# A change to a kernel

A Trainium2 kernel in raw Bass. Each change is traced through the code before it is run; then its result is given, and at the end why.

## The inputs

The reference program's inputs, by name, type and shape:

~~~text
x: float32 [4, 256, 256]
ctx_2048: float32 [4, 256, 256]
L0_ffn_router_weight: float32 [16, 256]
L0_ffn_router_bias: float32 [16]
L0_ffn_gate_up_proj: float32 [16, 256, 512]
L0_ffn_gate_up_proj_bias: float32 [16, 512]
L0_ffn_down_proj: float32 [16, 256, 256]
L0_ffn_down_proj_bias: float32 [16, 256]
~~~

## The kernel

This version passes the check below. Parts that the changes do not touch are left out, as marked.

~~~python
import math
from contextlib import ExitStack
import concourse.bass as bass
from concourse import mybir
F32 = mybir.dt.float32
F32R = mybir.dt.float32r
BF16 = mybir.dt.bfloat16
F16 = mybir.dt.float16
U32 = mybir.dt.uint32
I32 = mybir.dt.int32
ALU = mybir.AluOpType
ACT = mybir.ActivationFunctionType
AX = mybir.AxisListType
P = 128
# ... lines 15 to 18 left out
TOP_K = 4
WARM_UP = 36
def xattn_moe(nc, x, ctx_in, w_router, b_router, w_gu, b_gu, w_dn, b_dn, score_dram, out):
    B, S, D = x.shape
    E = w_router.shape[0]
    H = 16
    HD = D // H
    PAIRS = H // 2
    T = B * S
    NT = T // P
    TB = S // P
    KD = D // P
    F = w_dn.shape[1]
    FD = F // P
    SC = 1.0 / HD ** 0.5
    ST = 64
    UNITS = 6
    W = KD * 2 * F + FD * D
    NB = T * TOP_K // P + E - 1
    NB_PAD = NB + NB % 2
# ... lines 39 to 48 stand in the diff
        def sem(name):
            return es.enter_context(nc.semaphore(name))
        ps = es.enter_context(nc.psum_tensor("ps", [P, 8, 512], F32))
        SCORE, WORK, PVB = (0, 1, 2, 3), (4, 5, 6), 7
        ident = sb("ident", [P, P])
# ... lines 54 to 61 stand in the diff
        row_0 = sb("row_0", [P, 1])
        row_f = sb("row_f", [P, 1])
        row_thr = sb("row_thr", [P, 1])
# ... lines 65 to 73 stand in the diff
        prob = w_all[:, 6:10, :].rearrange("p e (a n) -> p (e a) n", n=512)
        stacks = w_all[:, 10:16, :].rearrange("p e n -> p (e n)")
# ... lines 76 to 83 stand in the diff
        y = y_ext[:, :, 0:D]
# ... lines 85 to 88 left out
        one_f = small[:, TB:TB + 1]
# ... lines 90 to 97 stand in the diff
        o_t = sb("o_t", [P, 4, S])
        r_den = sb("r_den", [P, TB, H])
        attn = sb("attn", [P, TB, D])
        y_hi = sb("y_hi", [P, KD, 2, S], F32R)
        y_lo = sb("y_lo", [P, KD, 2, S], F32R)
# ... lines 103 to 110 stand in the diff
        idx_f = sb("idx_f", [P, NT, TOP_K])
# ... lines 112 to 119 left out
        rank_i = sb("rank_i", [P, NT * TOP_K], I32)
        low_i = sb("low_i", [P, NT * TOP_K], I32)
# ... lines 122 to 127 stand in the diff
        live_b = sb("live_b", [P, 1], BF16)
        live_f = sb("live_f", [P, 1])
# ... lines 130 to 136 stand in the diff
        gate = v_flat[:, 0:2 * F].rearrange("p (r f) -> p r f", r=2)
        sig = v_flat[:, 2 * F:4 * F].rearrange("p (r f) -> p r f", r=2)
        up = v_flat[:, 4 * F:6 * F].rearrange("p (r f) -> p r f", r=2)
        glu = v_flat[:, 6 * F:8 * F].rearrange("p (r f) -> p r f", r=2)
        o_flat = o_t.rearrange("p g s -> p (g s)")
# ... lines 142 to 156 stand in the diff
        w_last = sem("w_last")
# ... lines 158 to 174 left out
        st_full = sem("st_full")
        exp_done = sem("exp_done")
        sel_done = sem("sel_done")
        pv_done = sem("pv_done")
# ... lines 179 to 192 stand in the diff
        b_rows_full = sem("b_rows_full")
        b_rows_ready = sem("b_rows_ready")
# ... lines 195 to 199 left out
        y_out = sem("y_out")
# ... lines 201 to 206 stand in the diff
        act_hot_ready = sem("act_hot_ready")
# ... lines 208 to 212 left out
        slots_full = sem("slots_full")
# ... lines 214 to 220 stand in the diff
        gu_done = sem("gu_done")
        g_ready = sem("g_ready")
        u_ready = sem("u_ready")
# ... lines 224 to 226 left out
        ht_full = sem("ht_full")
# ... lines 228 to 235 stand in the diff
        out_dma = sem("out_dma")
        def fwait(eng, s, n):
            if not isinstance(n, int) or n > 0:
                eng.wait_ge(s, n)
# ... lines 240 to 264 left out
        first = (("T", (0, 1, 2, 3, 4, 5)), ("X", (0, 1)), ("T", (6,)), ("X", (2, 3)), ("T", (7,)),
                 ("X", (4, 5, 6, 7, 8, 9, 10, 11)), ("M", (0,)))
# ... lines 267 to 270 left out
        PARTS = [(0, NT // 2), (NT // 2, NT - TB), (NT - TB, NT)]
# ... lines 272 to 284 left out
        slot_of = {u: i for i, u in enumerate(uses)}
        def by_act(n):
            return t_use(n)[2] == 1 or n == 0
        emptied = []
        n_act = n_dve = 0
        for kind, b, n in uses:
# ... lines 291 to 301 left out
        bank_of, before = [], []
# ... lines 303 to 326 left out
        def queries_out(eng, b, n):
            t, half, _ = t_use(n)
            u = ("T", b, n)
            eng.wait_ge(work_full, slot_of[u] + 1)
            if b >= 2:
                eng.wait_ge(st_full, 2 * UNITS * (b - 1))
            dst = q_t[:, b % 2, 4 * half:4 * half + 4, t * P:(t + 1) * P]
            src = ps[:, work_bank(u), :].rearrange("p (a q) -> p a q", a=4)
            if by_act(n):
# ... lines 336 to 341 stand in the diff
        block = es.enter_context(nc.Block())
        @block.sync
        def _(sp):
            def load_weights(e, done):
                sp.dma_start(w_all[:, e, 0:KD * 2 * F].rearrange("p (k n) -> p k n", k=KD),
                             w_gu[e].rearrange("(k p) n -> p k n", p=P)).then_inc(done, 16)
                sp.dma_start(w_all[:, e, KD * 2 * F:W].rearrange("p (k n) -> p k n", k=FD),
                             w_dn[e].rearrange("(k p) n -> p k n", p=P)).then_inc(done, 16)
# ... lines 350 to 357 left out
            sp.dma_start(b_down[0:E, :], b_dn[:, :]).then_inc(b_down_in, 16)
            load_weights(0, w_early)
            load_weights(1, w_early)
            for b in range(B):
                for half in range(2):
                    sp.wait_ge(*emptied[slot_of[("M", b, half)]])
                    for s in range(2):
# ... lines 365 to 433 stand in the diff
        def _(pool):
            done = [0]
            def step(ins):
                done[0] += 1
                ins.then_inc(pool_step, 1)
            def settle():
                pool.wait_ge(pool_step, done[0])
# ... lines 441 to 466 left out
            def values(b):
# ... lines 468 to 470 left out
                for t in range(TB):
                    pool.tensor_scalar(v_aug[:, b % 2, t, :, 0:HD],
                                       ctx_tok[:, TB * b + t, :].rearrange("p (h d) -> p h d", h=H),
                                       1.0, 1.0, ALU.mult, ALU.mult).then_inc(v_ready, 1)
            def select(u):
# ... lines 476 to 478 left out
                pool.affine_select(out=blk, in_=blk, compare_op=ALU.is_ge, fill=0.0, base=0,
                                   pattern=[[0, n], [1, P]], channel_multiplier=-1).then_inc(sel_done, 1)
# ... lines 481 to 505 stand in the diff
                pool.wait_ge(mask_ready, part + 1)
# ... lines 507 to 509 left out
            def hot_blocks(part, pairs):
# ... lines 511 to 517 stand in the diff
            stack_pads(1)
# ... lines 519 to 523 left out
            pool.affine_select(out=ident_b[:, :], in_=ident_b[:, :], compare_op=ALU.not_equal, fill=1.0, base=0,
                               pattern=[[-1, P]], channel_multiplier=1).then_inc(consts, 1)
            pool.affine_select(out=mask_diag[:, :, :], in_=mask_diag[:, :, :], compare_op=ALU.is_ge, fill=NEG,
                               base=0, pattern=[[0, 4], [-1, P]], channel_multiplier=1).then_inc(consts, 1)
# ... lines 528 to 532 left out
                        ).then_inc(v_pads, 1)
# ... lines 534 to 540 stand in the diff
                if kind == "S":
                    u = 2 * UNITS * b + 2 * n
# ... lines 543 to 558 left out
            def gather(i):
# ... lines 560 to 584 stand in the diff
                          ).then_inc(ctx_dma[0], 16)
            def stack_high(b):
                par = b % 2
                if b >= 2:
                    act.wait_ge(work_full, slot_of[("T", b - 2, 7)] + 1)
# ... lines 590 to 648 left out
            def scores_turned(part):
# ... lines 650 to 653 left out
                act.activation(score_t[0:E, lo % 4:lo % 4 + hi - lo, :], ps[0:E, PVB, 0:(hi - lo) * P]
# ... lines 655 to 668 stand in the diff
                                   scale=-1.0).then_inc(dist_ready, 1)
                chunks[0] += 1
                act.wait_ge(dist_ready, 4 * chunks[0])
                act.activation(table[:, first:first + 4, :], low_dist[:, :, :], ACT.Relu, bias=peak,
                               scale=scale).then_inc(act_hot_ready, 1)
# ... lines 674 to 680 stand in the diff
# ... lines 681 to 692 left out
# ... lines 693 to 698 stand in the diff
                fwait(act, gu_done, i - 2)
                act.activation(x_t[:, i % 3, :, :], ps[:, 2 + i % 2, 0:D].rearrange("p (k n) -> p k n", k=KD),
                               ACT.Copy).then_inc(xt_ready, 1)
            def sigmoid(i):
                act.wait_ge(g_ready, i + 1)
                fwait(act, glu_ready, i - 1)
                act.activation(sig[:, i % 2, :], gate[:, i % 2, :], ACT.Sigmoid, scale=ALPHA).then_inc(sig_ready, 1)
            def h_turned(i):
                act.wait_ge(ht_full, i + 1)
                fwait(act, dn_done, i - 1)
                act.activation(hid_t[:, i % 2, :, :], ps[:, 4 + i % 2, 0:F].rearrange("p (k n) -> p k n", k=FD),
# ... lines 710 to 723 stand in the diff
                if i < NB:
# ... lines 725 to 727 left out
                if 1 <= i <= NB:
# ... lines 729 to 734 stand in the diff
            def step(ins):
                done[0] += 1
                ins.then_inc(dve_step, 1)
            def settle():
                dve.wait_ge(dve_step, done[0])
# ... lines 740 to 799 left out
            def tokens_low(b):
                u = ("Y", b, 0)
                dve.wait_ge(yhi_ready, b + 1)
                dve.tensor_tensor(y_lo[:, :, b % 2, :], ps[:, work_bank(u), :].rearrange("p (k s) -> p k s", k=KD),
                                  y_hi[:, :, b % 2, :].bitcast(F32), ALU.subtract).then_inc(work_dve, 1)
            def small_weights():
                dve.wait_ge(small_t, 1)
                wr_ps = ps[:, 7, 0:KD * E].rearrange("p (k e) -> p k e", k=KD)
                step(dve.tensor_copy(wr_t[:, :, 0:E], wr_ps))
                settle()
# ... lines 810 to 840 stand in the diff
                t = slice(lo, hi)
# ... lines 842 to 844 left out
                dve.wait_ge(work_full, slot_of[u] + 1)
# ... lines 846 to 887 left out
            def places(part):
# ... lines 889 to 896 left out
                dve.tensor_tensor(picked[:, tk, :].rearrange("p (t k) e -> p t k e", k=TOP_K),
                                  onehot[:, tk, :].rearrange("p (t k) e -> p t k e", k=TOP_K),
                                  ranks.unsqueeze(2).to_broadcast([P, m, TOP_K, E]), ALU.mult).then_inc(work_dve, 1)
                dve.wait_ge(*emptied[slot_of[u]])
# ... lines 901 to 903 left out
                step(dve.tensor_scalar(low_i[:, tk], rank_i[:, tk], P - 1, None, ALU.bitwise_and))
                settle()
# ... lines 906 to 911 stand in the diff
                    dve.wait_ge(work_full, slot_of[("T", B - 1, 7)] + 1)
# ... lines 913 to 916 left out
            def hot_highs(part, pairs):
# ... lines 918 to 924 stand in the diff
                step(dve.tensor_scalar(live_f[:, :], ps[:, 3, 0:1], row_thr[:, :], None, ALU.is_gt))
                settle()
                dve.tensor_copy(live_b[:, :], live_f[:, :]).then_inc(live_ready, 1)
            def picks():
                dve.wait_ge(place_full, 1)
                settle()
                step(dve.tensor_copy(row_0[:, :], ps[:, 3, 8:9]))
# ... lines 932 to 944 stand in the diff
# ... lines 945 to 954 left out
            for kind, b, n in steps:
                if kind == "T" and t_use(n)[2] == 0:
                    if not by_act(n):
# ... lines 958 to 967 stand in the diff
# ... lines 968 to 1006 left out
# ... lines 1007 to 1012 stand in the diff
                fwait(dve, glu_ready, i - 1)
                dve.tensor_scalar(gate[:, i % 2, :], ps[:, i % 2, 0:2 * F:2], LIMIT, None, ALU.min
                                  ).then_inc(g_ready, 1)
            def up_out(i):
                fwait(dve, h_ready, i - 1)
                dve.tensor_scalar(up[:, i % 2, :], ps[:, i % 2, 1:2 * F:2], LIMIT, -LIMIT, ALU.min, ALU.max
                                  ).then_inc(u_ready, 1)
# ... lines 1020 to 1024 left out
            def hidden(i):
                dve.wait_ge(u_ready, i + 1)
                dve.wait_ge(glu_ready, i + 1)
                fwait(dve, ht_full, i - 1)
                dve.scalar_tensor_tensor(hid[:, i % 2, :], up[:, i % 2, :], 1.0, glu[:, i % 2, :], ALU.add, ALU.mult
                                         ).then_inc(h_ready, 1)
# ... lines 1031 to 1041 stand in the diff
                gate_out(i)
# ... lines 1043 to 1045 left out
                if i == NS - HOTS - 1:
# ... lines 1047 to 1060 stand in the diff
        def _(pe):
            def claim(use):
                i = slot_of[use]
                if before[i] is not None:
                    pe.wait_ge(*emptied[before[i]])
# ... lines 1066 to 1175 left out
            def router_logits(part, i):
                lo, hi = PARTS[part]
                if i == lo:
                    claim(("L", part, 0))
                    pe.wait_ge(*emptied[slot_of[("Y", (hi - 1) // TB, 0)]])
                mm = logits_of(part, i)
                if i == hi - 1:
                    mm.then_inc(work_full, 1)
            def ranks(part):
                lo, hi = PARTS[part]
# ... lines 1186 to 1192 stand in the diff
                    at = max(t + 1, lo)
                    mm = pe.matmul(ps[:, bank, (at - lo) * E:(hi - lo) * E].rearrange("p (t e) -> p t e", e=E), ones_b[:, :],
                                   mask[:, t, :].unsqueeze(1).to_broadcast([P, hi - at, E]),
                                   start=False, stop=True, skip_group_check=True)
                mm.then_inc(work_full, 1)
            def counts():
                pe.wait_ge(mask_rep_ready, len(PARTS))
                pe.wait_ge(exp_done, 2 * UNITS * B)
                for t in range(NT):
                    mm = pe.matmul(ps[:, 3, 0:1], mask_rep[:, t, :, :].rearrange("p e j -> p (e j)"), ones_b[:, 0:1],
# ... lines 1203 to 1207 left out
            def slots(part):
# ... lines 1209 to 1214 left out
                if part == 0:
                    pe.wait_ge(exp_done, 2 * UNITS * B)
                for j in pairs_of(part):
                    mm = pe.matmul(ps[:, 2, 0:P], vblk_hot[:, j, :], low_hot[:, j, :], start=(j == 0),
                                   stop=(j == NT * TOP_K - 1))
                if part == len(PARTS) - 1:
                    mm.then_inc(slots_full, 1)
# ... lines 1222 to 1229 stand in the diff
            pe.wait_ge(consts, 1)
# ... lines 1231 to 1267 left out
            def down_rows(b):
                pe.wait_ge(score_t_ready, max(b, 1))
# ... lines 1270 to 1280 stand in the diff
            down_rows(1)
# ... lines 1282 to 1295 left out
            def x_turn(i):
                pe.wait_ge(x_got[i % XG], 16 * (i // XG + 1))
                fwait(pe, xt_ready, i - 1)
                for k in range(KD):
                    tr = pe.transpose(ps[:, 2 + i % 2, k * P:(k + 1) * P], xg[:, i % XG, k * P:(k + 1) * P], ident[:, :])
# ... lines 1301 to 1307 stand in the diff
                if i == 10:
                    pe.wait_ge(w_late, 4 * 32)
# ... lines 1310 to 1326 stand in the diff
                fwait(pe, ht_ready, i - 1)
# ... lines 1328 to 1341 left out
            def last_sum(i):
                k = i - NS
                pe.wait_ge(o_ready, i + 1)
                if k == 0:
                    pe.wait_ge(row_hot_ready, LAST * NT)
                    pe.wait_ge(xt_ready, NB)
# ... lines 1348 to 1358 stand in the diff
                if i < NB:
# ... lines 1360 to 1372 left out
def kernel(**inputs):
# ... lines 1374 to 1379 left out
    for name in _INS:
        a = _np.ascontiguousarray(inputs[name])
        arrays[f"in_{name}_dram"] = a
        args.append(nc.dram_tensor(f"in_{name}_dram", a.shape, _mybir.dt.from_np(a.dtype), kind="ExternalInput").ap())
# ... lines 1384 to 1389 left out
~~~

## The check

Each version is built for the chip and then run in the instruction-level simulator with its race detector on. The run must end, and the outputs must be finite and agree with the reference within bounds. A version can fail by a data race, a semaphore race, a deadlock, NaN or inf, wrong values, a read of memory that it has not written, or a refusal by the build. The simulator fills memory that was never written with NaN and refuses most reads of bytes that still belong to an earlier tile.

## Change 1, to the kernel above

~~~diff
--- before.py
+++ after.py
@@ -39,10 +39,11 @@
     XG = 6
     LAST = 3
     NS = NB - LAST
-    ST_RING, P_RING = 4, 12
+    ST_RING, P_RING, O_RING = 4, 12, 4
+    HALF = T * TOP_K // 2
     assert (B, TB, KD, FD, E, P * 8) == (4, 2, 2, 2, 16, T)
-    y_dram = nc.dram_tensor("y_rows", (T + P, D + E), F32, kind="Internal").ap()
-    acc = [nc.dram_tensor(f"acc_rows{j}", (T + P, D), F32, kind="Internal").ap() for j in range(2)]
+    y_dram = nc.dram_tensor("y_rows", (T, D + E), F32, kind="Internal").ap()
+    pair_dram = nc.dram_tensor("pair_rows", (2 * HALF + 1 + P * NB_PAD, D), F32, kind="Internal").ap()
     with ExitStack() as es:
         def sb(name, shape, dt=F32):
             return es.enter_context(nc.sbuf_tensor(name, shape, dt))
@@ -54,8 +55,7 @@
         ident_b = sb("ident_b", [P, P], BF16)
         mask_diag = sb("mask_diag", [P, 4, P], BF16)
         iota_c = sb("iota_c", [P, P])
-        tok_id = sb("tok_id", [P, NT])
-        pad_id = sb("pad_id", [P, 1])
+        pad_id = sb("pad_id", [P, NB_PAD])
         row_i = sb("row_i", [P, 1], I32)
         row_e = sb("row_e", [P, 1], I32)
         row_j = sb("row_j", [P, 1], I32)
@@ -65,9 +65,10 @@
         expert_of = sb("expert_of", [P, P], F32R)
         before_b = sb("before_b", [P, P], BF16)
         ones_b = sb("ones_b", [P, P], BF16)
-        sel_e = sb("sel_e", [P, E], BF16)
+        pair_v = sb("pair_v", [P, NT * TOP_K])
+        pair_k = sb("pair_k", [P, NT * TOP_K])
         iota_h = sb("iota_h", [P, P], F16)
-        zeros = sb("zeros", [P, D + E])
+        zeros = sb("zeros", [P, D])
         b_down = sb("b_down", [P, D])
         score_t = sb("score_t", [P, NT // 2, P])
         w_all = sb("w_all", [P, E, W])
@@ -76,8 +77,6 @@
         half_st = 2 * TB * H * ST
         q_stack = stacks[:, 0:half_st].rearrange("p (a t h c) -> p a t h c", a=2, t=TB, h=H).bitcast(F32R)
         k_stack = stacks[:, half_st:2 * half_st].rearrange("p (a t h c) -> p a t h c", a=2, t=TB, h=H).bitcast(F32R)
-        raw_b = w_all[:, 5, 0:2 * F]
-        mid_b = w_all[:, 5, 2 * F:4 * F]
         x_tok = sb("x_tok", [P, NT, D])
         ctx_tok = sb("ctx_tok", [P, NT, D])
         y_ext = sb("y_ext", [P, NT, D + E])
@@ -90,8 +89,6 @@
         var_eps = sb("var_eps", [P, 2, NT])
         rstd = sb("rstd", [P, 2, NT])
         q_norm = sb("q_norm", [P, 2, TB, D])
-        q_t = sb("q_t", [P, 2, PAIRS, S], F32R)
-        k_t = sb("k_t", [P, 2, PAIRS, S], F32R)
         v_aug = sb("v_aug", [P, 2, TB, H, 32])
         neg_max = sb("neg_max", [P, 2, TB, 2, 2, 4])
         max_t = stacks[0:PAIRS, 2 * half_st:E * W - 10 * W].rearrange("p (a h s) -> p a h s", a=2, h=2).bitcast(F32R)
@@ -103,8 +100,6 @@
         wr_sb = w_all[0:E, 4, 0:D]
         br_sb = sb("br_sb", [P, E])
         wr_t = sb("wr_t", [P, KD, 2 * E], F32R)
-        bias_w = sb("bias_w", [P, 2 * F], BF16)
-        bias_1 = sb("bias_1", [P, 2 * F], BF16)
         logits = sb("logits", [P, NT, E])
         top8 = sb("top8", [P, NT, 8])
         idx8 = sb("idx8", [P, NT, 8], U32)
@@ -122,6 +117,7 @@
         high_i = sb("high_i", [P, NT * TOP_K], I32)
         low_f = sb("low_f", [P, NT * TOP_K])
         vblk_f = sb("vblk_f", [P, NT * TOP_K])
+        vblk_g = sb("vblk_g", [P, NT * TOP_K])
         low_hot = stacks[:, 4 * W:4 * W + NT * TOP_K * P // 2].bitcast(F16).rearrange("p (j n) -> p j n", n=P)
         vblk_hot = sb("vblk_hot", [P, NT * TOP_K, P], F16)
         low_dist = mask_diag.rearrange("p a n -> p (a n)").bitcast(F16).rearrange("p (a n) -> p a n", n=P)
@@ -130,7 +126,11 @@
         pick = sb("pick", [P, NB_PAD], F32R)
         slots_t = sb("slots_t", [P, P], F32R)
         pad_f = sb("pad_f", [P, NB_PAD])
-        slot_tok = sb("slot_tok", [P, NB_PAD], U32)
+        late_f = sb("late_f", [P, NB_PAD])
+        pair_i = sb("pair_i", [P, NB_PAD], I32)
+        tile_i = sb("tile_i", [P, NB_PAD], I32)
+        slot_tok = sb("slot_tok", [P, NB_PAD], I32)
+        slot_row = sb("slot_row", [P, NB_PAD], I32)
         block_e = sb("block_e", [P, NB_PAD], I32)
         xg = ctx_tok.rearrange("p t d -> p (t d)")[:, 0:XG * (D + E)].rearrange("p (r n) -> p r n", r=XG)
         v_flat = v_aug.rearrange("p a t h c -> p (a t h c)")
@@ -142,15 +142,21 @@
         hid = o_flat[:, 0:2 * F].rearrange("p (r f) -> p r f", r=2)
         hid_t = o_flat[:, 2 * F:4 * F].rearrange("p (r k n) -> p r k n", r=2, k=FD)
         x_t = q_norm.rearrange("p a t d -> p (a t d)")[:, 0:3 * D].rearrange("p (r k n) -> p r k n", r=3, k=KD)
-        o_sb = x_tok[:, 0:3, :]
-        parts = [y_ext.rearrange("p t d -> p (t d)")[:, 0:NT * D].rearrange("p (t d) -> p t d", t=NT),
-                 vblk_hot.rearrange("p j n -> p (j n)").bitcast(F32).rearrange("p (t d) -> p t d", t=NT)]
-        row_hot = q_t.rearrange("p a b s -> p (a b s)")[:, 0:LAST * T].rearrange("p (l t n) -> p l t n", l=LAST, t=NT)
+        y_flat = y_ext.rearrange("p t d -> p (t d)")
+        o_sb = y_flat[:, 0:O_RING * D].rearrange("p (r d) -> p r d", r=O_RING)
+        planes = w_all[:, 0:6, :].rearrange("p e n -> p (e n)")[:, 0:NT * TOP_K * D].rearrange("p (t k d) -> p t k d", t=NT, k=TOP_K)
+        hot_flat = vblk_hot.rearrange("p j n -> p (j n)").bitcast(F32)
+        row_hot = [hot_flat[:, 0:T].rearrange("p (t n) -> p t n", t=NT), hot_flat[:, T:2 * T].rearrange("p (t n) -> p t n", t=NT),
+                   y_flat[:, O_RING * D:O_RING * D + T].rearrange("p (t n) -> p t n", t=NT)]
         last_tok = sb("last_tok", [P, LAST])
+        with nc.sbuf_tensor("qk_t", [P, 2, 2, PAIRS, S], F32R) as qk_t:
+            q_t, k_t = qk_t[:, :, 0, :, :], qk_t[:, :, 1, :, :]
+        bias_all = sb("bias_all", [P, E, 2 * F])
         x_in = [sem(f"x_in{b}") for b in range(B)]
         ctx_dma = [sem(f"ctx_in{b}") for b in range(B)]
         small_in = sem("small_in")
-        bias_in = sem("bias_in")
+        bias_in = [sem(f"bias_in{j}") for j in range(2)]
+        bias_put = sem("bias_put")
         w_early = sem("w_early")
         w_mid = sem("w_mid")
         w_late = sem("w_late")
@@ -179,14 +185,11 @@
         o_evac = sem("o_evac")
         y_ready = sem("y_ready")
         yhi_ready = sem("yhi_ready")
-        raw_b_zero = sem("raw_b_zero")
         ffn_consts = sem("ffn_consts")
         tables_ready = sem("tables_ready")
-        bias_ready = sem("bias_ready")
         zero_rows = sem("zero_rows")
         x1_ready = sem("x1_ready")
-        acc_in = sem("acc_in")
-        x1_out_done = [sem(f"x1_out{b}") for b in range(B)]
+        pairs_zero = sem("pairs_zero")
         b_down_in = sem("b_down_in")
         score_t_full = sem("score_t_full")
         score_t_ready = sem("score_t_ready")
@@ -201,6 +204,7 @@
         rank_full = sem("rank_full")
         count_full = sem("count_full")
         vblk_ready = sem("vblk_ready")
+        spread_ready = sem("spread_ready")
         vblk_hot_ready = sem("vblk_hot_ready")
         low_ready = sem("low_ready")
         dist_ready = sem("dist_ready")
@@ -214,7 +218,9 @@
         slots_t_ready = sem("slots_t_ready")
         slot_full = sem("slot_full")
         slot_tok_ready = sem("slot_tok_ready")
+        block_e_full = sem("block_e_full")
         block_e_ready = sem("block_e_ready")
+        slot_row_ready = sem("slot_row_ready")
         x_got = [sem(f"x_got{r}") for r in range(XG)]
         xt_full = sem("xt_full")
         xt_ready = sem("xt_ready")
@@ -228,8 +234,9 @@
         ht_ready = sem("ht_ready")
         dn_done = sem("dn_done")
         o_ready = sem("o_ready")
-        added = [sem("added_even"), sem("added_odd")]
+        o_out = [sem(f"o_out{r}") for r in range(O_RING)]
         back = [sem(f"back{j}") for j in range(4)]
+        halves_ready = sem("halves_ready")
         sum_ready = sem("sum_ready")
         row_hot_ready = sem("row_hot_ready")
         last_full = sem("last_full")
@@ -336,6 +343,8 @@
                 eng.activation(dst, src, ACT.Copy).then_inc(work_act, 1)
             else:
                 eng.tensor_copy(dst, src).then_inc(work_dve, 1)
+        def row_bank(b):
+            return (0, 1, 0, 5)[b]
         def pairs_of(part):
             lo, hi = PARTS[part]
             return range(lo * TOP_K, hi * TOP_K)
@@ -365,69 +374,54 @@
                         sp.dma_start(q_t[64 * s + 32:64 * s + 33, b % 2, 4 * half:4 * half + 4, :].bitcast(F32),
                                      max_t[4 * s:4 * s + 4, b % 2, half, :].bitcast(F32)
                                      ).then_inc(max_rows[b % 2][half], 16)
-                    if b == 0 and half == 1:
-                        sp.wait_ge(raw_b_zero, 1)
-                        for j in range(3):
-                            sp.dma_start(raw_b[32 * j:32 * j + E, 0:2 * F], b_gu[:, :]).then_inc(bias_in, 16)
-                    if 2 * b + half < 3:
+                    if 2 * b + half < 4:
                         e = 2 + 2 * b + half
                         if e == 4:
                             sp.wait_ge(small_t, 1)
                         load_weights(e, w_early)
-                    if b == B - 1 and half == 0:
-                        sp.wait_ge(bias_ready, 1)
-                        load_weights(5, w_early)
-                    if b == 2 and half == 0:
+                    if b >= 2:
                         sp.wait_ge(zero_rows, 1)
-                        sp.dma_start(y_dram[T:T + P, :], zeros[:, :]).then_inc(y_out, 16)
-                        sp.dma_start(acc[0][T:T + P, :], zeros[:, 0:D]).then_inc(acc_in, 16)
-                        sp.dma_start(acc[1][T:T + P, :], zeros[:, 0:D]).then_inc(acc_in, 16)
+                        at = (b - 2) * (HALF + 1) + half * HALF // 2
+                        sp.dma_start(pair_dram[at:at + HALF // 2, :].rearrange("(p r) d -> p r d", p=P),
+                                     zeros[:, :].unsqueeze(1).to_broadcast([P, HALF // 2 // P, D])
+                                     ).then_inc(pairs_zero, 16)
             sp.wait_ge(work_full, slot_of[("T", B - 1, 7)] + 1)
             for half in range(2):
                 sp.wait_ge(max_rows[1][half], 64)
             for e in range(10, 14):
                 load_weights(e, w_late)
-            def x1_out(b):
-                sp.wait_ge(x1_ready, TB * (b + 1))
-                sp.dma_start(acc[0][b * S:(b + 1) * S, :].rearrange("(t p) d -> p t d", p=P),
-                             x_tok[:, TB * b:TB * b + TB, :]).then_inc(x1_out_done[b], 16)
-            def b_rows_out(b):
-                sp.wait_ge(b_rows_ready, b + 1)
-                sp.dma_start(acc[1][b * S:(b + 1) * S, :].rearrange("(t p) d -> p t d", p=P),
-                             x_tok[:, TB * b:TB * b + TB, :]).then_inc(acc_in, 16)
+            def biases(par):
+                sp.wait_ge(st_full, 2 * UNITS * (B - 1 + par))
+                sp.dma_start(bias_all[:, par * E // 2:(par + 1) * E // 2, :],
+                             b_gu[par * E // 2:(par + 1) * E // 2, :].partition_broadcast(P)).then_inc(bias_in[par], 16)
             def y_rows(part):
                 lo, hi = PARTS[part]
                 sp.wait_ge(y_ready, hi)
                 sp.wait_ge(score_ready, part + 1)
                 sp.dma_start(y_dram[lo * P:hi * P, :].rearrange("(t p) d -> p t d", p=P),
                              y_ext[:, lo:hi, :]).then_inc(y_out, 16)
-            for b in range(B - 1):
-                x1_out(b)
+            biases(0)
             y_rows(0)
+            biases(1)
             sp.wait_ge(pv_done, 2 * B)
             for e in range(6, 10):
                 load_weights(e, w_mid)
-            x1_out(B - 1)
-            b_rows_out(0)
-            b_rows_out(1)
             y_rows(1)
-            b_rows_out(2)
             y_rows(2)
-            b_rows_out(3)
             sp.wait_ge(slots_full, 1)
             sp.wait_ge(x_got[3], 16)
             for e in range(14, 16):
                 load_weights(e, w_last)
             sp.wait_ge(xt_full, NB)
-            for s in range(2):
-                sp.wait_ge(added[s], 16 * (NS // 2))
-                for j in range(4):
-                    sp.dma_start(parts[s][:, 2 * j:2 * j + 2, :],
-                                 acc[s][2 * j * P:(2 * j + 2) * P, :].rearrange("(t p) d -> p t d", p=P)
-                                 ).then_inc(back[j], 16)
+            for r in range(O_RING):
+                sp.wait_ge(o_out[r], 16 * len(range(r, NS, O_RING)))
+            for t in range(NT):
+                at = t * TOP_K * P + t // (NT // 2)
+                sp.dma_start(planes[:, t, :, :], pair_dram[at:at + TOP_K * P, :].rearrange("(k p) d -> p k d", p=P)
+                             ).then_inc(back[t // TB], 16)
             for j in range(4):
                 sp.wait_ge(sum_ready, j + 1)
-                sp.dma_start(out[j].rearrange("(t p) d -> p t d", p=P), parts[0][:, 2 * j:2 * j + 2, :]
+                sp.dma_start(out[j].rearrange("(t p) d -> p t d", p=P), x_tok[:, 2 * j:2 * j + 2, :]
                              ).then_inc(out_dma, 16)
             sp.wait_ge(out_dma, 64)
         @block.gpsimd
@@ -481,25 +475,22 @@
             def ffn_tables():
                 pool.iota(iota_c[:, :], pattern=[[1, P]], base=0, channel_multiplier=0,
                           allow_small_or_imprecise_dtypes=True).then_inc(ffn_consts, 1)
-                pool.iota(tok_id[:, :], pattern=[[P, NT]], base=1, channel_multiplier=1,
+                for h in range(2):
+                    pool.iota(pair_v[:, h * HALF // P:(h + 1) * HALF // P], pattern=[[TOP_K * P, NT // 2], [(P, -P)[h], TOP_K]],
+                              base=(-HALF, (TOP_K - 1) * P + 1)[h], channel_multiplier=1,
+                              allow_small_or_imprecise_dtypes=True).then_inc(ffn_consts, 1)
+                pool.iota(pair_k[:, :], pattern=[[0, NT], [1, TOP_K]], base=0, channel_multiplier=0,
                           allow_small_or_imprecise_dtypes=True).then_inc(ffn_consts, 1)
-                pool.iota(pad_id[:, :], pattern=[[0, 1]], base=T + 1, channel_multiplier=1,
+                pool.iota(pad_id[:, :], pattern=[[P, NB_PAD]], base=HALF + 1, channel_multiplier=1,
                           allow_small_or_imprecise_dtypes=True).then_inc(ffn_consts, 1)
                 pool.iota(row_i[:, :], pattern=[[0, 1]], base=0, channel_multiplier=1).then_inc(ffn_consts, 1)
                 pool.memset(ones_b[:, :], 1.0).then_inc(ffn_consts, 1)
                 pool.memset(one_f[:, :], 1.0).then_inc(ffn_consts, 1)
                 step(pool.memset(before_b[:, :], 0.0))
-                step(pool.memset(sel_e[:, :], 0.0))
             def ffn_selects():
                 settle()
                 pool.affine_select(out=before_b[:, :], in_=before_b[:, :], compare_op=ALU.is_ge, fill=1.0, base=0,
                                    pattern=[[-1, P]], channel_multiplier=1).then_inc(ffn_consts, 1)
-                for row in (0, 32, 64):
-                    settle()
-                    step(pool.affine_select(out=sel_e[:, :], in_=sel_e[:, :], compare_op=ALU.not_equal,
-                                            fill=1.0, base=-row, pattern=[[-1, E]], channel_multiplier=1))
-                settle()
-                pool.memset(bias_w[:, :], 0.0).then_inc(ffn_consts, 1)
                 pool.memset(zeros[:, :], 0.0).then_inc(zero_rows, 1)
             def counted(part):
                 lo, hi = PARTS[part]
@@ -511,7 +502,7 @@
                 pool.wait_ge(vblk_ready, part + 1)
                 for j in pairs:
                     pool.tensor_scalar(vblk_hot[:, j, :], iota_h[:, :], vblk_f[:, j:j + 1],
-                                       tok_id[:, j // TOP_K:j // TOP_K + 1], ALU.is_equal, ALU.mult
+                                       pair_v[:, j:j + 1], ALU.is_equal, ALU.mult
                                        ).then_inc(vblk_hot_ready, 1)
             stack_pads(0)
             ffn_tables()
@@ -534,7 +525,6 @@
             dup(1)
             stack_low(pool, 1)
             values(0)
-            pool.memset(raw_b[:, :], 0.0).then_inc(raw_b_zero, 1)
             ffn_selects()
             values(1)
             for kind, b, n in steps:
@@ -560,25 +550,26 @@
                 pool.indirect_dma_start(out=xg[:, i % XG, :], out_offset=None, in_=y_dram[:, :],
                                         in_offset=bass.IndirectOffsetOnAxis(ap=slot_tok[:, i:i + 1], axis=0)
                                         ).then_inc(x_got[i % XG], 16)
-            def add_rows(i):
+            def rows_out(i):
                 pool.wait_ge(o_ready, i + 1)
-                fwait(pool, added[i % 2], 16 * (i // 2))
-                pool.indirect_dma_start(out=acc[i % 2][:, :],
-                                        out_offset=bass.IndirectOffsetOnAxis(ap=slot_tok[:, i:i + 1], axis=0),
-                                        in_=o_sb[:, i % 3, :], in_offset=None, compute_op=ALU.add
-                                        ).then_inc(added[i % 2], 16)
+                pool.indirect_dma_start(out=pair_dram[:, :],
+                                        out_offset=bass.IndirectOffsetOnAxis(ap=slot_row[:, i:i + 1], axis=0),
+                                        in_=o_sb[:, i % O_RING, :], in_offset=None).then_inc(o_out[i % O_RING], 16)
             pool.wait_ge(slot_tok_ready, 1)
-            pool.wait_ge(y_out, 16 * (1 + len(PARTS)))
+            pool.wait_ge(y_out, 16 * len(PARTS))
             for i in range(XG):
                 gather(i)
-            for b in range(B):
-                pool.wait_ge(x1_out_done[b], 16)
-            pool.wait_ge(acc_in, 16 * (2 + B))
+            pool.wait_ge(slot_row_ready, 1)
+            pool.wait_ge(pairs_zero, 64)
             for i in range(NB):
                 if i < NS:
-                    add_rows(i)
+                    rows_out(i)
                 if i + XG < NB:
                     gather(i + XG)
+            for j in range(4):
+                pool.wait_ge(back[j], 32)
+                pool.tensor_tensor(planes[:, 2 * j:2 * j + 2, 2, :], planes[:, 2 * j:2 * j + 2, 2, :],
+                                   planes[:, 2 * j:2 * j + 2, 3, :], ALU.add).then_inc(halves_ready, 1)
         @block.scalar
         def _(act):
             act.dma_start(ctx_tok[:, 0:TB, :], ctx_in[0].rearrange("(t p) d -> p t d", p=P)
@@ -655,14 +646,13 @@
                                .rearrange("p (t n) -> p t n", n=P), ACT.Copy).then_inc(score_t_ready, 1)
             def b_rows(b):
                 act.wait_ge(b_rows_full, b + 1)
-                act.wait_ge(x1_out_done[b], 16)
                 act.wait_ge(y_ready, TB * (b + 1))
-                act.activation(x_tok[:, TB * b:TB * b + TB, :], ps[:, b % 2, :].rearrange("p (t d) -> p t d", t=TB),
+                act.activation(x_tok[:, TB * b:TB * b + TB, :], ps[:, row_bank(b), :].rearrange("p (t d) -> p t d", t=TB),
                                ACT.Copy).then_inc(b_rows_ready, 1)
             chunks = [0]
             def spread(table, source, part, first, scale, peak):
-                act.wait_ge(vblk_ready, part + 1)
                 act.wait_ge(low_ready, part + 1)
+                fwait(act, spread_ready, part)
                 fwait(act, act_hot_ready, chunks[0])
                 for c in range(4):
                     act.activation(low_dist[:, c, :], iota_h[:, :], ACT.Abs, bias=source[:, first + c:first + c + 1],
@@ -674,7 +664,7 @@
             def spread_lows(part, first):
                 spread(low_hot, low_f, part, first, -1.0, one_f[:, :])
             def spread_highs(part, first):
-                spread(vblk_hot, vblk_f, part, first, -2.0 * T, tok_id[:, first // TOP_K:first // TOP_K + 1])
+                spread(vblk_hot, vblk_g, part, first, -2.0 * HALF, pair_v[:, first:first + 1])
             top_exp(1)
             act.wait_ge(work_full, slot_of[("X", B - 1, 11)] + 1)
             spread_lows(0, 0)
@@ -693,6 +683,19 @@
             act.wait_ge(slots_full, 1)
             act.activation(slots_t[:, :], ps[:, 2, 0:P], ACT.Copy).then_inc(slots_t_ready, 1)
             scores_turned(2)
+            expert = []
+            def bias_in_bank(i):
+                if i == 0:
+                    act.wait_ge(block_e_ready, 1)
+                    act.wait_ge(bias_in[0], 16)
+                if i == E // 2:
+                    act.wait_ge(bias_in[1], 16)
+                expert.append(act.value_load(block_e[0:1, i:i + 1], min_val=0, max_val=E - 1))
+                fwait(act, u_ready, i - 1)
+                act.activation(ps[:, i % 2, :], bias_all[:, bass.ds(expert[i], 1), :].rearrange("p a n -> p (a n)"),
+                               ACT.Copy).then_inc(bias_put, 1)
+            bias_in_bank(0)
+            bias_in_bank(1)
             b_rows(3)
             def x_turned(i):
                 act.wait_ge(xt_full, i + 1)
@@ -710,14 +713,12 @@
                                ACT.Copy).then_inc(ht_ready, 1)
             def weighted(i):
                 if i == 0:
-                    act.wait_ge(block_e_ready, 1)
-                    act.wait_ge(acc_in, 16 * (2 + B))
-                e = act.value_load(block_e[0:1, i:i + 1], min_val=0, max_val=E - 1)
+                    act.wait_ge(y_out, 16 * len(PARTS))
                 act.wait_ge(dn_done, i + 1)
-                if i - 3 < NS:
-                    fwait(act, added[(i - 3) % 2], 16 * ((i - 3) // 2 + 1))
-                act.activation(o_sb[:, i % 3, :], ps[:, 6 + i % 2, 0:D], ACT.Copy,
-                               scale=xg[:, i % XG, bass.ds(e + D, 1)]).then_inc(o_ready, 1)
+                if i - O_RING < NS:
+                    fwait(act, o_out[i % O_RING], 16 * (i // O_RING))
+                act.activation(o_sb[:, i % O_RING, :], ps[:, 6 + i % 2, 0:D], ACT.Copy,
+                               scale=xg[:, i % XG, bass.ds(expert[i] + D, 1)]).then_inc(o_ready, 1)
             x_turned(0)
             x_turned(1)
             for i in range(NB + 2):
@@ -729,6 +730,7 @@
                     h_turned(i - 1)
                 if i + 2 < NB:
                     x_turned(i + 2)
+                    bias_in_bank(i + 2)
         @block.vector
         def _(dve):
             done = [0]
@@ -810,31 +812,18 @@
                 dve.tensor_tensor(wr_t[:, :, E:2 * E], wr_ps, wr_t[:, :, 0:E].bitcast(F32), ALU.subtract
                                   ).then_inc(small_done, 1)
             def block_tables():
-                dve.wait_ge(ffn_consts, 6)
+                dve.wait_ge(ffn_consts, 8)
                 step(dve.tensor_copy(iota_h[:, :], iota_c[:, :]))
                 step(dve.tensor_scalar(row_j[:, :], row_i[:, :], 7, None, ALU.bitwise_and))
                 step(dve.tensor_scalar(row_e[:, :], row_i[:, :], 3, None, ALU.logical_shift_right))
                 settle()
                 step(dve.tensor_scalar(row_0[:, :], row_j[:, :], 0.0, None, ALU.is_equal))
-                step(dve.tensor_copy(row_f[:, :], row_e[:, :]))
+                step(dve.tensor_scalar(row_f[:, :], row_e[:, :], -1.0, float(E - 1), ALU.mult, ALU.add))
+                step(dve.tensor_scalar(pair_k[:, :], pair_k[:, :], 1.0 / 32, None, ALU.mult))
                 settle()
                 dve.tensor_copy(expert_of[:, :], row_f[:, :].to_broadcast([P, P])).then_inc(tables_ready, 1)
                 step(dve.scalar_tensor_tensor(row_thr[:, :], row_j[:, :], float(P), row_0[:, :], ALU.mult,
                                               ALU.subtract))
-            def bias_high():
-                dve.wait_ge(bias_in, 48)
-                dve.wait_ge(ffn_consts, 8)
-                step(dve.tensor_copy(bias_1[:, :], raw_b[:, :]))
-                settle()
-                step(dve.tensor_copy(bias_w[0:32, :], bias_1[0:32, :]))
-                step(dve.tensor_tensor(mid_b[:, :], raw_b[:, :], bias_1[:, :], ALU.subtract))
-            def bias_low():
-                settle()
-                step(dve.tensor_copy(bias_1[:, :], mid_b[:, :]))
-                settle()
-                step(dve.tensor_copy(bias_w[32:64, :], bias_1[32:64, :]))
-                dve.tensor_tensor(bias_w[64:96, :], mid_b[64:96, :], bias_1[64:96, :], ALU.subtract
-                                  ).then_inc(bias_ready, 1)
             def router_logit(part):
                 lo, hi = PARTS[part]
                 m = hi - lo
@@ -906,6 +895,9 @@
                 dve.scalar_tensor_tensor(vblk_f[:, tk], idx_f[:, t, :].rearrange("p t k -> p (t k)"), 8.0,
                                          high_i[:, tk], ALU.mult, ALU.add).then_inc(vblk_ready, 1)
                 dve.tensor_copy(low_f[:, tk], low_i[:, tk]).then_inc(low_ready, 1)
+                if part > 0:
+                    dve.wait_ge(vblk_ready, part + 1)
+                    dve.tensor_tensor(vblk_g[:, tk], vblk_f[:, tk], pair_k[:, tk], ALU.subtract).then_inc(spread_ready, 1)
             def hot_lows(part, pairs):
                 dve.wait_ge(low_ready, part + 1)
                 if part == 0:
@@ -918,7 +910,7 @@
                 dve.wait_ge(vblk_ready, part + 1)
                 for j in pairs:
                     dve.tensor_scalar(vblk_hot[:, j, :], iota_h[:, :], vblk_f[:, j:j + 1],
-                                      tok_id[:, j // TOP_K:j // TOP_K + 1], ALU.is_equal, ALU.mult
+                                      pair_v[:, j:j + 1], ALU.is_equal, ALU.mult
                                       ).then_inc(late_high_ready, 1)
             def live_blocks():
                 dve.wait_ge(count_full, 1)
@@ -932,13 +924,25 @@
                 settle()
                 dve.tensor_scalar(pick[:, :], iota_c[:, 0:NB_PAD], row_0[:, :], live_f[:, :], ALU.is_equal, ALU.mult
                                   ).then_inc(pick_ready, 1)
+            def block_experts():
+                dve.wait_ge(block_e_full, 1)
+                dve.tensor_scalar(block_e[:, :], ps[:, 6, 0:NB_PAD], -1.0, float(E - 1), ALU.mult, ALU.add
+                                  ).then_inc(block_e_ready, 1)
             def slot_tokens():
+                found = ps[:, 3, 0:NB_PAD]
                 dve.wait_ge(slot_full, 1)
-                step(dve.tensor_scalar(pad_f[:, :], ps[:, 3, 0:NB_PAD], 0.5, pad_id[:, :], ALU.is_lt, ALU.mult))
-                settle()
-                dve.scalar_tensor_tensor(slot_tok[:, :], ps[:, 3, 0:NB_PAD], -1.0, pad_f[:, :], ALU.add, ALU.add
+                step(dve.tensor_scalar(late_f[:, :], found, 0.0, None, ALU.is_gt))
+                settle()
+                step(dve.scalar_tensor_tensor(pair_i[:, :], found, float(HALF), late_f[:, :], ALU.add, ALU.subtract))
+                settle()
+                step(dve.tensor_scalar(tile_i[:, :], pair_i[:, :], 2, (NT - 1) * P, ALU.logical_shift_right, ALU.bitwise_and))
+                settle()
+                dve.scalar_tensor_tensor(slot_tok[:, :], pair_i[:, :], P - 1, tile_i[:, :], ALU.bitwise_and, ALU.bitwise_or
                                          ).then_inc(slot_tok_ready, 1)
-                dve.tensor_copy(block_e[:, :], ps[:, 3, 64:64 + NB_PAD]).then_inc(block_e_ready, 1)
+                step(dve.scalar_tensor_tensor(pad_f[:, :], found, 0.0, pad_id[:, :], ALU.is_equal, ALU.mult))
+                settle()
+                dve.scalar_tensor_tensor(slot_row[:, :], found, float(HALF), pad_f[:, :], ALU.add, ALU.add
+                                         ).then_inc(slot_row_ready, 1)
             dve.wait_ge(x_in[0], 16)
             row_stats(0)
             row_stats(1)
@@ -958,10 +962,6 @@
                         queries_out(dve, b, n)
                     if b == 0 and n == 2:
                         queries(1)
-                    if b == 2 and n == 4:
-                        bias_high()
-                    if b == 3 and n == 4:
-                        bias_low()
                 elif kind == "X":
                     row_max(b, n)
                     if b >= 2 and n == 5:
@@ -1007,6 +1007,7 @@
             live_blocks()
             router_scores(2)
             picks()
+            block_experts()
             slot_tokens()
             def gate_out(i):
                 dve.wait_ge(gu_done, i + 1)
@@ -1031,11 +1032,12 @@
             def last_rows():
                 dve.wait_ge(slots_full, 1)
                 dve.wait_ge(slot_tok_ready, 1)
-                step(dve.tensor_copy(last_tok[:, :], slot_tok[:, NS:NB]))
+                dve.wait_ge(y_out, 16 * len(PARTS))
+                step(dve.tensor_tensor(last_tok[:, :], pad_f[:, NS:NB], slot_tok[:, NS:NB], ALU.add))
                 settle()
             def row_hots(k):
                 for n in (2 * k, 2 * k + 1):
-                    dve.tensor_scalar(row_hot[:, n // NT, n % NT, :], iota_c[:, :], float(n % NT * P),
+                    dve.tensor_scalar(row_hot[n // NT][:, n % NT, :], iota_c[:, :], float(n % NT * P),
                                       last_tok[:, n // NT:n // NT + 1], ALU.add, ALU.is_equal).then_inc(row_hot_ready, 1)
             HOTS = LAST * NT // 2
             for i in range(NB):
@@ -1047,14 +1049,22 @@
                     last_rows()
                 if NS - HOTS <= i < NS:
                     row_hots(i - (NS - HOTS))
+            def plane_sum(j):
+                rows = slice(2 * j, 2 * j + 2)
+                dve.wait_ge(back[j], 32)
+                step(dve.tensor_tensor(planes[:, rows, 0, :], planes[:, rows, 0, :], planes[:, rows, 1, :], ALU.add))
+                settle()
+                step(dve.tensor_tensor(x_tok[:, rows, :], x_tok[:, rows, :], planes[:, rows, 0, :], ALU.add))
+                dve.wait_ge(halves_ready, j + 1)
+                settle()
+                step(dve.tensor_tensor(x_tok[:, rows, :], x_tok[:, rows, :], planes[:, rows, 2, :], ALU.add))
+            dve.wait_ge(b_rows_ready, B)
             for j in range(4):
-                dve.wait_ge(back[j], 32)
-                step(dve.tensor_tensor(parts[0][:, 2 * j:2 * j + 2, :], parts[0][:, 2 * j:2 * j + 2, :],
-                                       parts[1][:, 2 * j:2 * j + 2, :], ALU.add))
+                plane_sum(j)
             settle()
             for j in range(4):
                 dve.wait_ge(last_full, j + 1)
-                dve.tensor_tensor(parts[0][:, 2 * j:2 * j + 2, :], parts[0][:, 2 * j:2 * j + 2, :],
+                dve.tensor_tensor(x_tok[:, 2 * j:2 * j + 2, :], x_tok[:, 2 * j:2 * j + 2, :],
                                   ps[:, (2, 3, 1, 0)[j], :].rearrange("p (t d) -> p t d", t=TB), ALU.add
                                   ).then_inc(sum_ready, 1)
         @block.tensor
@@ -1186,7 +1196,7 @@
                 bank = claim(("R", part, 0))
                 pe.wait_ge(mask_ready, part + 1)
                 if part == 0:
-                    pe.wait_ge(ffn_consts, 7)
+                    pe.wait_ge(ffn_consts, 9)
                 mm = pe.matmul(ps[:, bank, 0:(hi - lo) * E], before_b[:, :], mask[:, lo:hi, :].rearrange("p t e -> p (t e)"),
                                start=True, stop=True, skip_group_check=True)
                 for t in range(hi - 1):
@@ -1222,8 +1232,8 @@
             def block_slots():
                 pe.wait_ge(pick_ready, 1)
                 pe.wait_ge(tables_ready, 1)
-                pe.matmul(ps[:, 3, 64:64 + NB_PAD], expert_of[:, :], pick[:, :], start=True, stop=True,
-                          skip_group_check=True)
+                pe.matmul(ps[:, 6, 0:NB_PAD], expert_of[:, :], pick[:, :], start=True, stop=True,
+                          skip_group_check=True).then_inc(block_e_full, 1)
                 pe.wait_ge(slots_t_ready, 1)
                 pe.matmul(ps[:, 3, 0:NB_PAD], slots_t[:, :], pick[:, :], start=True, stop=True,
                           skip_group_check=True).then_inc(slot_full, 1)
@@ -1270,11 +1280,16 @@
                 if b == 0:
                     pe.wait_ge(b_down_in, 16)
                     pe.wait_ge(exp_done, 2 * UNITS * B)
-                if b >= 2:
-                    pe.wait_ge(b_rows_ready, b - 1)
+                if b == 2:
+                    pe.wait_ge(b_rows_ready, 1)
+                if b == 3:
+                    pe.wait_ge(*emptied[slot_of[("R", 2, 0)]])
+                pe.wait_ge(x1_ready, TB * (b + 1))
                 for t in range(TB):
-                    mm = pe.matmul(ps[:, b % 2, t * D:(t + 1) * D], score_t[0:E, (TB * b + t) % 4, :], b_down[0:E, :],
-                                   start=(t == 0), stop=True, skip_group_check=True)
+                    rows = ps[:, row_bank(b), t * D:(t + 1) * D]
+                    pe.matmul(rows, ident[:, :], x_tok[:, TB * b + t, :], start=(t == 0), stop=False, skip_group_check=True)
+                    mm = pe.matmul(rows, score_t[0:E, (TB * b + t) % 4, :], b_down[0:E, :],
+                                   start=False, stop=True, skip_group_check=True)
                 mm.then_inc(b_rows_full, 1)
             scores_t(0)
             down_rows(0)
@@ -1301,7 +1316,6 @@
                 tr.then_inc(xt_full, 1)
             def gate_up(i):
                 if i == 0:
-                    pe.wait_ge(bias_ready, 1)
                     pe.wait_ge(w_early, 6 * 32)
                 if i == 6:
                     pe.wait_ge(w_mid, 4 * 32)
@@ -1310,17 +1324,13 @@
                 if i == 14:
                     pe.wait_ge(w_last, 2 * 32)
                 e = pe.value_load(block_e[0:1, i:i + 1], min_val=0, max_val=E - 1)
-                if i < 2:
-                    pe.wait_ge(b_rows_ready, B - 1 + i)
-                fwait(pe, u_ready, i - 1)
                 o = ps[:, i % 2, :]
-                pe.matmul(o, sel_e[:, bass.ds(e, 1)].to_broadcast([P, P]), bias_w[:, :],
-                          start=True, stop=False)
+                pe.wait_ge(bias_put, i + 1)
                 pe.wait_ge(xt_ready, i + 1)
                 for k in range(KD):
                     mm = pe.matmul(o, x_t[:, i % 3, k, :],
                                    w_all[:, bass.ds(e, 1), k * 2 * F:(k + 1) * 2 * F].rearrange("p a n -> p (a n)"),
-                                   start=False, stop=(k == KD - 1))
+                                   start=False, stop=(k == KD - 1), skip_group_check=True)
                 mm.then_inc(gu_done, 1)
             def h_turn(i):
                 pe.wait_ge(h_ready, i + 1)
@@ -1348,11 +1358,12 @@
                     pe.wait_ge(u_ready, NB)
                 for t in range(NT):
                     mm = pe.matmul(ps[:, (2, 3, 1, 0)[t // TB], (t % TB) * D:(t % TB + 1) * D],
-                                   row_hot[:, k, t, :].bitcast(F32), o_sb[:, i % 3, :],
+                                   row_hot[k][:, t, :], o_sb[:, i % O_RING, :],
                                    start=(k == 0 and t % TB == 0), stop=(k == LAST - 1), skip_group_check=True)
                     if k == LAST - 1 and t % TB == 1:
                         mm.then_inc(last_full, 1)
             pe.wait_ge(block_e_ready, 1)
+            pe.wait_ge(slot_row_ready, 1)
             x_turn(0)
             x_turn(1)
             for i in range(NB + 2):
~~~

### Trace

1. Hunks in order.
 - Constants and DRAM: O_RING = 4, HALF; `pair_dram` replaces two accumulators.
 - Tables: `pair_v`, `pair_k`, `vblk_g`, `late_f`, `pair_i`, `tile_i`, `slot_row`; `pad_id` widened.
 - Views: `o_sb` in `y_ext`, `planes` in experts 0-5 of `w_all`, `row_hot` in `vblk_hot` and `y_ext`; `bias_all` allocated after `qk_t` is released.
 - SP: expert 5 loaded in the loop, zeroing of `pair_dram`, `biases`, `planes` loads.
 - Pool: iotas, `rows_out`, half the plane sums.
 - ACT: `bias_in_bank`, `row_bank`, spread with `vblk_g`.
 - DVE: `block_experts`, `slot_tokens`, `plane_sum`.
 - PE: block experts to bank 6, residual through `ident`, gate_up without its start matmul.

2. Sizes. KD = FD = 2 gives D = F = 256; T = 1024, NT = 8, NB = 32 + 15 = 47, NB_PAD = 48, NS = 44, HALF = 2048, W = 1536. `qk_t` is 2·2·8·256·4 = 32768 bytes per partition; `bias_all` is 16·512·4 = 32768. Removed tables exceed the small new ones, so space does not grow if `bias_all` takes the released bytes.

3. Does the bias DMA overwrite live queries? Half 0 of `bias_all` covers parity 0 of `qk_t`, last used by batch 2. `sp.wait_ge(st_full, 2 * UNITS * (B - 1 + par))` gives 36 for parity 0, three batches of 12, and 48 for parity 1. That matches the counting of `queries_out`, which waits 2·UNITS·(b−1) before reusing parity b%2. Closed.

4. Semaphore `ffn_consts`: iota_c 1, pair_v 2, pair_k 1, pad_id 1, row_i, ones_b, one_f make 8; before_b makes 9. DVE waits 8, PE waits 9. Both agree.

5. Pair codes. Half 0: −2048 + 512t + 128k + p, range −2048..−1. Half 1: 385 + 512t' − 128k + p, range 1..2048. Integers to 2048 are exact in fp16. In `spread_highs`, the distance at the match is k/32, and −4096·k/32 = −128k added to the k = 0 peak gives exactly `pair_v`. At a neighbour the distance is at least 29/32, giving −3712 plus at most 2048, so Relu gives 0. `vblk_g` is written only for part > 0, tiles 4-7, where the peak is positive. `fwait(act, spread_ready, part)` sees 1 and 2. Closed.

6. Decoding. First half: `pair_i` = found + 2048, 0..2047; second: minus `late_f`, 2048..4095. (pair>>2) & 896 is 128t, so `slot_tok` is 128t + p. Empty slots decode to token 512, a valid row. `slot_row` is 0..2047, 2049..4096, or for empties 4097 + 128i + p, at most 10240; the tensor has 4097 + 6144 = 10241 rows. In bounds. The largest code needs one bit more in F32R than before; the Trainium skill does not say where F32R rounds, so a small doubt stays.

7. Is each row read by `planes` written? The four zero DMAs cover 0..2047 and 2049..4096, 1024 rows each, and `pool.wait_ge(pairs_zero, 64)` precedes the scatters. `at = t*512 + t//4` skips row 2048. Scatters may be in flight together on one tensor; real rows are unique, and pads get separate rows per block, so no bytes overlap.

8. Output ring. ACT waits `o_out[i % 4]` at 16·(i//4): i = 4 gives 16, i = 23 gives 80 on ring 3, i = 46 gives 176 on ring 2, which gets 11 scatters (2..42). SP waits 16·11 on each ring. Each ring has its own semaphore and one DMA in flight. `o_sb` overlays `y_ext`, and `act.wait_ge(y_out, 16 * len(PARTS))` precedes the first write. `last_rows` waits the same count before `row_hot[2]`, and `slots_full` before `row_hot[0:2]`.

9. `planes` ends at 8192 of 9216 floats in experts 0-5. Could blocks 44-46 still read those weights? SP has waited for scatters through block 43. Blocks are in expert order, and `block_e` = 15 − the product makes dead blocks 15 rather than 0, so late blocks use late experts. Loads of experts 14 and 15 are untouched by `planes`. Closed for ordinary expert counts.

10. Does gate_up without start accumulate onto the bias? The Trainium skill's PSUM page says ACT writes leave the written bits alone, and a matmul without first_mm adds where the bit is set. `down_rows(1)` and `down_rows(2)` clear banks 1 and 0 at t = 0 and then write columns 0-255 and 256-511 on 128 partitions: all 512 columns are set. With 2F = 512, gate_up covers the same columns and later uses keep the bits. The nonzero seed warned about there is safe only because of this. Row 3 goes to bank 5, so banks 0 and 1 need no further clear.

11. Bias reuse. For i = 2 ACT waits `u_ready` 1, after `up_out(0)` read bank 0; for i = 46 it waits 45. PE waits `bias_put` i + 1. In loop trip i ACT needs `up_out(i)` for bias i+2, which depends on gate_up(i) and earlier hidden results only; no cycle. `bias_in_bank(0)` before `b_rows(3)` waits `block_e_ready`, which depends on picks and PE `block_slots`; `down_rows(3)` depends on `scores_turned(2)`, already issued. The placement of `b_rows(2)` and `down_rows(3)` lies in left-out lines.

12. Bank 5: `down_rows(3)` waits for R part 2 emptied; the bank choice of the last uses is left out. `h_turn(1)` reuses bank 5 through h_ready, glu_ready, sig_ready from ACT after `b_rows(3)`; ScalarE's queue is strict FIFO. Bank 6: written after `pick_ready`, read by `block_experts`, and PE waits `block_e_ready` before the block loop. Bank 3: PE now waits `slot_row_ready` before `x_turn(1)` overwrites the codes.

13. Residual. `down_rows` waits `x1_ready`, adds `x_tok` through F32 `ident`, and `b_rows` overwrites `x_tok` after `b_rows_full` and `y_ready`. This replaces the removed accumulator waits. At the end DVE waits `b_rows_ready` B.

14. Final sums. Two plane DMAs per `back[j]` give 32; DVE and Pool both wait 32 and touch planes 0-1 and 2-3. `halves_ready` j+1 and a `settle` precede each dependent read. `last_tok` adds `pad_f` (at least 2049), so pads match no token. `sum_ready` precedes the output DMA.

15. Legality: Pool touches only SBUF; ACT writes fp32 PSUM; bitwise steps use I32 tensors. Expert loads on ACT keep a few values alive until `weighted`, which the printed lines do not contradict.

16. No fault is found. The riskiest access is the bias seed in PSUM, closed by `down_rows` setting all 512 columns' bits. Doubts that remain: the reuse of `qk_t` bytes, hidden bank choices and F32R exactness. The forecast is a pass.

Verdict before the run: it passes the check (chance of passing: 77 in 100).

### Result

The version passed the check. It also gave the right result on a Trainium2 chip.

## Why change 1 passed

A near version failed with a data race:

~~~text
RaceCondition: Single-core race (core 0)
WRITE(pair_rows) without proper synchronization with prior op WRITE(pair_rows) that updates o_out3 to 32, but this WRITE only waited on o_out3 >= 16. Both are SDMA packets (numbered per (queue, engine) ring, over the whole run, in the order their producers registered them): prior is packet #20 on SWDGE queue 0 (qPoolDynamic) engine 10; current is packet #24 on SWDGE queue 0 (qPoolDynamic) engine 10: same ring (engine 10), but no packet from #20 up to (not including) #24 carries DMB or WB, and a bit on the later packet itself orders nothing before it. Remedy: DMB or WB on the earlier packet (or [cut]
[cut]
~~~

From that version to this one:

~~~diff
--- before.py
+++ after.py
@@ -44,5 +44,5 @@
     assert (B, TB, KD, FD, E, P * 8) == (4, 2, 2, 2, 16, T)
     y_dram = nc.dram_tensor("y_rows", (T, D + E), F32, kind="Internal").ap()
-    pair_dram = nc.dram_tensor("pair_rows", (2 * HALF + 1 + P, D), F32, kind="Internal").ap()
+    pair_dram = nc.dram_tensor("pair_rows", (2 * HALF + 1 + P * NB_PAD, D), F32, kind="Internal").ap()
     with ExitStack() as es:
         def sb(name, shape, dt=F32):
@@ -56,5 +56,5 @@
         mask_diag = sb("mask_diag", [P, 4, P], BF16)
         iota_c = sb("iota_c", [P, P])
-        pad_id = sb("pad_id", [P, 1])
+        pad_id = sb("pad_id", [P, NB_PAD])
         row_i = sb("row_i", [P, 1], I32)
         row_e = sb("row_e", [P, 1], I32)
@@ -482,5 +482,5 @@
                 pool.iota(pair_k[:, :], pattern=[[0, NT], [1, TOP_K]], base=0, channel_multiplier=0,
                           allow_small_or_imprecise_dtypes=True).then_inc(ffn_consts, 1)
-                pool.iota(pad_id[:, :], pattern=[[0, 1]], base=HALF + 1, channel_multiplier=1,
+                pool.iota(pad_id[:, :], pattern=[[P, NB_PAD]], base=HALF + 1, channel_multiplier=1,
                           allow_small_or_imprecise_dtypes=True).then_inc(ffn_consts, 1)
                 pool.iota(row_i[:, :], pattern=[[0, 1]], base=0, channel_multiplier=1).then_inc(ffn_consts, 1)
@@ -940,5 +940,5 @@
                 dve.scalar_tensor_tensor(slot_tok[:, :], pair_i[:, :], P - 1, tile_i[:, :], ALU.bitwise_and, ALU.bitwise_or
                                          ).then_inc(slot_tok_ready, 1)
-                step(dve.tensor_scalar(pad_f[:, :], found, 0.0, pad_id[:, :], ALU.is_equal, ALU.mult))
+                step(dve.scalar_tensor_tensor(pad_f[:, :], found, 0.0, pad_id[:, :], ALU.is_equal, ALU.mult))
                 settle()
                 dve.scalar_tensor_tensor(slot_row[:, :], found, float(HALF), pad_f[:, :], ALU.add, ALU.add
~~~

The place most easily broken is the dump rows for empty slots. `rows_out` waits only for `o_ready`, and ACT's wait on `o_out` delays block i only for block i − 4 on the same ring (`16 * (i // O_RING)`), so several scatters can be open together. Safety rests on no two blocks writing the same row.

Real codes are nonzero and unique. An empty slot has `found` 0, and `pattern=[[P, NB_PAD]]` with `base=HALF + 1` sends it to row 4097 + 128i + p. This is distinct for each block and is at most 10240, within 10241 rows.

The near version's `pad_id` was `[P, 1]`, so the same partition p left empty in two blocks meant the same row 4097 + p. Its message shows this: the prior WRITE raises `o_out3` to 32, which is block 7's scatter, and the later one knows only `o_out3 >= 16`, the value ACT awaited for block 7. The later write is likely block 8, 9 or 10, since block 11 waits for 32.

Both packets share one ring. The rule comes from the message and agrees with the Trainium skill's DMA page: one engine or queue does not order two writes. The plane loads stop at row 4096, so the shared rows were never read. Harm on a chip from that race is therefore unlikely (not run).

The trace in hindsight. Step 7 decided it: "pads get separate rows per block". Step 6 supplies the row numbers, which recount correctly. Step 16 instead named the bias seed as the riskiest access. That closure also holds, since `down_rows` sets all 512 columns in banks 0 and 1.

Step 15's "Pool touches only SBUF" holds for Pool's compute operands; the DMAs it issues, such as those of `rows_out`, also reach DRAM.

Step 9's "ordinary expert counts" can be widened: six experts fill at most 32 + 6 = 38 blocks, so block 44 cannot use experts 0 to 5.

The pass settles, for the tested inputs, the build's space and the F32R codes. Steps 11, 12 and 16 leaned on left-out order or bank choices, which the simulator run found free of races.

To carry over. When serialised scatters are replaced by a ring that keeps several open, check that every destination row, including the dump rows of padding, is distinct across the blocks that can be in flight together.
